# A change to a kernel

A Trainium2 kernel in raw Bass. Each change is traced through the code before it is run; then its result is given, and at the end why.

## The inputs

From the reference program:

~~~python
kernel_name = 'mk_flamingo_gated_d1_seqx_r8_7691e2'
~~~

The reference program's inputs, by name, type and shape:

~~~text
x: float32 [8, 56, 128]
ctx_1024: float32 [8, 1500, 128]
g_xattn: float32 [1]
g_ffn: float32 [1]
L0_xattn_w_q: float32 [128, 128]
L0_xattn_w_k: float32 [128, 128]
L0_xattn_w_v: float32 [128, 128]
L0_xattn_w_o: float32 [128, 128]
L0_ffn_gate_w: float32 [8, 128]
L0_ffn_gate_up_w: float32 [8, 1024, 128]
L0_ffn_down_w: float32 [8, 128, 512]
~~~

## The kernel

This version passes the check below. Parts that the changes do not touch are left out, as marked.

~~~python
from contextlib import ExitStack
import concourse.bass as bass
from concourse import mybir
B, TQ, D = 8, 56, 128
TK = 1500
H, HD = 16, 8
E, F = 8, 512
EPS = 1e-5
SCALE = HD ** -0.5
TOK = B * TQ
NR = 4
RT = TOK // NR
KT = -(-TK // 128)
LAST = TK - 128 * (KT - 1)
KPAD = 128 * KT
NCH = 3
CK = 512
PARTS = [(0, CK), (CK, TK - CK)]
G, GC = 4, 4 * TQ
# ... lines 20 to 24 left out
MR = 96
KR = MR + 2 * HP
MOVES = 16 * 3
NU = 2 * B
RUN = 4
RUNS = KT // RUN
FIRST_EXP = 3
FIRST_NORM = 3
UM = NCH * HP
AHEAD = UM // 2
RING = UM + 3
RING0 = UM + AHEAD + 3
TAIL = 7
# ... lines 38 to 44 stand in the diff
    if first and n < HP:
        return n, 0
    if first:
        return (n - HP) // 2, 1 + (n - HP) % 2
    return n // NCH, n % NCH
def flamingo_block(nc, x, ctxT, g_attn, g_ffn, wqT, wkT, wvT, wo, gwT, guT, dnT, out):
    f32, f32r = mybir.dt.float32, mybir.dt.float32r
    ALU, ACT, AX = mybir.AluOpType, mybir.ActivationFunctionType, mybir.AxisListType
    with ExitStack() as stack:
# ... lines 54 to 57 left out
        def sem(name):
            return stack.enter_context(nc.semaphore(name))
        kx = sb("kx", [128, 4, 2, KPAD], f32r)
        qx = sb("qx", [128, 2, G, GC], f32r)
        q_parts = sb("q_parts", [MR, G, TOK], f32r)
        k_high = sb("k_high", [128, 2, KPAD], f32r)
        k_low = sb("k_low", [128, 2, KPAD], f32r)
        k_full = sb("k_full", [128, KPAD])
        ctx_sb = sb("ctx_sb", [128, 2, KPAD])
        v_sb = sb("v_sb", [128, 2, KT, VW])
# ... lines 68 to 71 left out
        part_max = sb("part_max", [PC, HP, NCH])
        neg_max = sb("neg_max", [PC, HP])
        neg_max_parts = sb("neg_max_parts", [PC, 2, HP], f32r)
        wq_sb, wk_sb, wv_sb = sb("wq_sb", [D, G, MR]), sb("wk_sb", [D, D]), sb("wv_sb", [D, D])
        wo_sb = sb("wo_sb", [128, 4, D])
        gw_sb = sb("gw_sb", [D, E])
        gu_sb = sb("gu_sb", [D, E, 2 * F])
        dn_sb = sb("dn_sb", [128, E, FT, D])
        x_sb = sb("x_sb", [RT, NR, D])
        xn = sb("xn", [RT, NR, D])
        xnT = sb("xnT", [D, TOK])
        x1 = ctx_sb[0:RT, 0, CK:2 * CK].rearrange("t (r d) -> t r d", r=NR)
        stats = sb("stats", [RT, NR, 6])
        mean_var = sb("mean_var", [RT, NR, 2])
        var_eps = sb("var_eps", [RT, NR])
        rstd = sb("rstd", [RT, NR])
        minus_half = sb("minus_half", [RT, NR])
# ... lines 89 to 91 left out
        head_mask3 = sb("head_mask3", [128, G, 4])
        head_mask = sb("head_mask", [128, 4])
# ... lines 94 to 99 left out
        before = sb("before", [RT, E, E])
        logits = sb("logits", [RT, NR, E])
        row8 = sb("row8", [RT, 4, NR])
        pr = sb("pr", [RT, NR, E])
        rank = sb("rank", [RT, NR, E])
        comb = sb("comb", [RT, NR, E])
        comb_parts = sb("comb_parts", [RT, NR, 2, E], f32r)
        combT = q_parts[0:16, 0, :]
        out_sb = xn
        o_flat = o_norm[:, :, :, :, :].rearrange("p r s b c -> p (r s b c)")
        greater = ctx_sb[0:RT, 0, 0:NR * E * E].rearrange("t (r e j) -> t r e j", r=NR, e=E)
        equal = ctx_sb[0:RT, 1, 0:NR * E * E].rearrange("t (r e j) -> t r e j", r=NR, e=E)
# ... lines 112 to 114 left out
        hact_parts = kx_flat[:, 12 * F:12 * F + 2 * FT * TOK].rearrange("p (j s t) -> p j s t", j=FT, s=2)
        x_high = kx_flat[:, 12 * F + 2 * FT * TOK:12 * F + (2 * FT + 1) * TOK]
        x_low = kx_flat[:, 12 * F + (2 * FT + 1) * TOK:12 * F + (2 * FT + 2) * TOK]
        x_expert_high = k_high[:, 0, 0:2 * TOK].rearrange("p (a t) -> p a t", a=2)
        x_expert_low = k_low[:, 0, 0:2 * TOK].rearrange("p (a t) -> p a t", a=2)
        zeros = k_high[:, 0, 2 * TOK:2 * TOK + 128]
        x_expert = k_full[:, 0:TOK]
        hact = probs[:, 0:FT, :]
        hact_late = [probs[:, 0:FT, :], probs[:, FT:2 * FT, :]]
        gelu_sb = v_sb[:, :, :, :].rearrange("k a t c -> k (a t c)")[:, 0:2 * FT * TOK].rearrange(
# ... lines 125 to 135 stand in the diff
        up_banks = [score_ps[:, 2, :], misc_ps[:, :], max_ps[:, 2, :]]
        out_banks = gate_banks + up_banks[0:2]
        x_loaded, wo_loaded, ffn_loaded, g_loaded = map(sem, ("x_loaded", "wo_loaded", "ffn_loaded", "g_loaded"))
        wk_loaded, wq_loaded, wv_loaded = map(sem, ("wk_loaded", "wq_loaded", "wv_loaded"))
        ctx_begun = [sem("ctx_begun0"), sem("ctx_begun1")]
        ctx_loaded = [sem("ctx_loaded0"), sem("ctx_loaded1")]
        kx_begun = [sem("kx_begun0"), sem("kx_begun1")]
        kx_loaded = [[sem(f"kx_loaded{u}{g}") for g in range(2)] for u in range(4)]
# ... lines 144 to 150 stand in the diff
        blank_ready, ident_ready, rows_ready, heads_ready = map(sem, ("blank_ready", "ident_ready", "rows_ready", "heads_ready"))
        scores_done, exp_done, pv_done = map(sem, ("scores_done", "exp_done", "pv_done"))
        max_done, max_taken = map(sem, ("max_done", "max_taken"))
        nm_step = sem("nm_step")
        o_saved, o_norm_ready = map(sem, ("o_saved", "o_norm_ready"))
        ln_step, tanh_ready = map(sem, ("ln_step", "tanh_ready"))
        wo_done, x1_ready = map(sem, ("wo_done", "x1_ready"))
        logits_done, logits_exp, router_step, comb_ready = map(sem, ("logits_done", "logits_exp", "router_step", "comb_ready"))
        combT_done, combT_saved = map(sem, ("combT_done", "combT_saved"))
        select_ready, bc_done, xe_full, xe_high, xe_ready, x_split = map(sem, ("select_ready", "bc_done", "xe_full", "xe_high", "xe_ready", "x_split"))
        weights_high, weights_low, zeros_ready = map(sem, ("weights_high", "weights_low", "zeros_ready"))
        gate_done, up_done, gelu_ready, hact_full, hact_high, hact_ready, down_done = map(
            sem, ("gate_done", "up_done", "gelu_ready", "hact_full", "hact_high", "hact_ready", "down_done"))
        y_saved, yT_done, out_ready, stored = map(sem, ("y_saved", "yT_done", "out_ready", "stored"))
        block = stack.enter_context(nc.Block())
        def bc(ap, shape):
            return ap.to_broadcast(shape)
# ... lines 168 to 173 left out
        def ring(u, k):
            return RING0 + RING * u + k
# ... lines 176 to 185 left out
        def block_diagonal(eng, b, par, h):
            src = q_parts[:, 2 * h:2 * h + 2, bass.ds(TQ * b, TQ)].bitcast(f32).unsqueeze(2)
            mask = head_mask[0:MR, :].unsqueeze(1).unsqueeze(3)
            return eng.tensor_tensor(qx[0:MR, par, 2 * h:2 * h + 2, :].rearrange("p g (h c) -> p g h c", h=4),
                                     bc(src, [MR, 2, 4, TQ]), bc(mask, [MR, 2, 4, TQ]), ALU.mult)
# ... lines 191 to 197 left out
        def _(sp):
# ... lines 199 to 201 left out
            sp.dma_start(x_sb[:, :, :], x).then_inc(x_loaded, 16)
            sp.dma_start(wk_sb[:, :], wkT).then_inc(wk_loaded, 16)
            sp.dma_start(ctx_sb[:, 0, 0:CK], ctxT[0][:, 0:CK]).then_inc(ctx_begun[0], 16)
            sp.dma_start(ctx_sb[:, 0, CK:2 * CK], ctxT[0][:, CK:2 * CK]).then_inc(ctx_begun[1], 16)
            sp.dma_start(ctx_sb[:, 0, 2 * CK:TK], ctxT[0][:, 2 * CK:TK]).then_inc(ctx_loaded[0], 16)
# ... lines 207 to 210 left out
            sp.wait_ge(k_low_saved, NCH)
# ... lines 212 to 214 left out
            sp.wait_ge(v_done, NCH)
            sp.dma_start(ctx_sb[:, 0, 0:TK], ctxT[2]).then_inc(ctx_loaded[0], 16)
            sp.wait_ge(k_low_saved, 2 * NCH)
# ... lines 218 to 220 left out
            def body(i, par, ctx_next=True):
                b = batch(i, par)
                if ctx_next:
                    sp.wait_ge(v_done, NCH * (b + 2))
                    sp.dma_start(ctx_sb[:, 1 - par, 0:TK], ctxT[b + 3]).then_inc(ctx_loaded[1 - par], 16)
                sp.wait_ge(k_low_saved, NCH * (b + 3))
                sp.wait_ge(scores_done, KT * (2 * b + 1))
                move_unit(par, 0)
                sp.wait_ge(scores_done, KT * (2 * b + 2))
                move_unit(par, 1)
                load_expert(b)
            def load_expert(e):
                sp.dma_start(gu_sb[:, e, :], guT[:, e, :]).then_inc(ffn_loaded, 16)
                sp.dma_start(dn_sb[:, e, :, :], dnT[:, e, :, :]).then_inc(ffn_loaded, 16)
# ... lines 235 to 245 left out
        def _(pool):
            steps = [0]
            def serial(ins):
                steps[0] += 1
                ins.then_inc(pool_step, 1)
                pool.wait_ge(pool_step, steps[0])
            serial(nc.gpsimd.memset(minus_half[:, :], -0.5))
            serial(nc.gpsimd.memset(ident[:, :], 0.0))
            nc.gpsimd.affine_select(out=ident[:, :], in_=ident[:, :], compare_op=ALU.not_equal, fill=1.0,
                                    base=0, pattern=[[-1, 128]], channel_multiplier=1).then_inc(ident_ready, 1)
            serial(nc.gpsimd.memset(row_mask[:, :], 0.0))
            serial(nc.gpsimd.affine_select(out=row_mask[:, :], in_=row_mask[:, :], compare_op=ALU.not_equal,
# ... lines 258 to 260 left out
            serial(nc.gpsimd.memset(head_mask3[:, :, :], 1.0))
            serial(nc.gpsimd.affine_select(out=head_mask3[:, :, :], in_=head_mask3[:, :, :], compare_op=ALU.is_ge,
                                           fill=0.0, base=0, pattern=[[-32, G], [-HD, 4]], channel_multiplier=1))
            nc.gpsimd.affine_select(out=head_mask3[:, :, :], in_=head_mask3[:, :, :], compare_op=ALU.is_ge,
                                    fill=0.0, base=HD - 1, pattern=[[32, G], [HD, 4]], channel_multiplier=-1
                                    ).then_inc(heads_ready, 1)
            pool.wait_ge(var_ready, 1)
            nc.gpsimd.tensor_tensor(rstd[:, :], var_eps[:, :], minus_half[:, :], ALU.pow).then_inc(rstd_ready, 1)
# ... lines 269 to 275 stand in the diff
                serial(nc.gpsimd.affine_select(out=pair_mask[:, :], in_=pair_mask[:, :], compare_op=ALU.not_equal,
                                               fill=1.0, base=-r, pattern=[[-1, HP]], channel_multiplier=1))
            serial(nc.gpsimd.memset(den_sel[:, :], 0.0))
            sel = den_sel[:, :].rearrange("k (j m) -> k j m", j=4)
            serial(nc.gpsimd.affine_select(out=sel, in_=sel, compare_op=ALU.not_equal, fill=1.0,
                                           base=-16, pattern=[[-32, 4], [0, 32]], channel_multiplier=1))
            serial(nc.gpsimd.memset(before[:, :, :], 1.0))
            nc.gpsimd.affine_select(out=before[:, :, :], in_=before[:, :, :], compare_op=ALU.is_ge, fill=0.0,
                                    base=-1, pattern=[[1, E], [-1, E]], channel_multiplier=0).then_inc(consts, 1)
            def stage(b, par, h):
                block_diagonal(nc.gpsimd, b, par, h).then_inc(qx_ready, 1)
            def k_rest(b, par, n):
                start, size = chunk(n)
                pool.wait_ge(k_saved, 2 * (NCH * b + n + 1))
# ... lines 290 to 305 stand in the diff
                pool.wait_ge(max_taken, ring(u, turn) + 1)
                nc.gpsimd.tensor_tensor(o_norm[:, i, 2 * h:2 * h + 2, par, :],
                                        o_sb[:, PC * h:PC * h + PC].rearrange(half, s=2),
                                        inv_den[:, PC * h:PC * h + PC].rearrange(half, s=2), ALU.mult
                                        ).then_inc(o_norm_ready, 1)
            def body(i, par):
                b = batch(i, par)
                pool.wait_ge(scores_done, KT * 2 * b + 1)
                stage(b + 1, 1 - par, 1)
                k_rest(b + 2, par, 0)
                pool.wait_ge(scores_done, KT * (2 * b + 1))
                stage(b + 2, par, 0)
                k_rest(b + 2, par, 1)
                normalise(i, par, 0)
                k_rest(b + 2, par, 2)
# ... lines 321 to 324 left out
            pool.wait_ge(scores_done, KT * (NU - 4) + 1)
            stage(B - 1, 1, 1)
            normalise(3, 0, 0)
            def weights_rest(kind, e, par, made):
                pool.wait_ge(weights_high, made)
                nc.gpsimd.tensor_tensor(weight_parts[:, kind, par, 1, :], weights_of(kind, e),
                                        weight_parts[:, kind, par, 0, :].bitcast(f32), ALU.subtract
                                        ).then_inc(weights_low, 1)
            def split_weights(kind, e, made):
                nc.gpsimd.tensor_copy(weight_parts[:, kind, e, 0, :], weights_of(kind, e)).then_inc(weights_high, 1)
                weights_rest(kind, e, e, made)
            def select(e, par):
                nc.gpsimd.tensor_copy(expert_now[:, par, :], expert_sel[:, e, :].bitcast(f32)).then_inc(select_ready, 1)
            pool.wait_ge(ffn_loaded, 16 * (1 + 2 * E))
# ... lines 339 to 348 stand in the diff
            pool.wait_ge(var_ready, 3)
            nc.gpsimd.tensor_tensor(rstd[:, NR - 1:NR], var_eps[:, NR - 1:NR], minus_half[:, NR - 1:NR], ALU.pow
                                    ).then_inc(rstd_ready, 1)
            pool.wait_ge(select_all, 1)
            weights_rest(GATE, 2, 0, 5)
# ... lines 354 to 373 left out
        def _(act):
# ... lines 375 to 378 left out
            act.dma_start(gw_sb[:, :], gwT).then_inc(ffn_loaded, 16)
            act.wait_ge(scratch_ready, 1)
            nc.scalar.activation(scratch[:, :], scratch[:, :], ACT.Exp).then_inc(exp_done, FIRST_EXP)
            def k_copy(b, par, n, bank, whole=True):
                start, size = chunk(n)
                act.wait_ge(k_done, NCH * b + n + 1)
                nc.scalar.activation(k_high[:, par, start:start + size], bank[:, 0:size], ACT.Copy
                                     ).then_inc(k_saved, 1 if whole else 2)
                if whole:
                    nc.scalar.activation(k_full[:, start:start + size], bank[:, 0:size], ACT.Copy).then_inc(k_saved, 1)
# ... lines 389 to 392 left out
            def v_copy(b, par, n):
                act.wait_ge(v_done, 3 * b + n + 1)
                dst = v_sb[:, par, 4 * n:4 * n + 4, 0:VP * NP].rearrange("k t (p c) -> k t p c", p=NP)[:, :, :, 0:16]
                src = misc_ps[:, :].rearrange("k (t p c) -> k t p c", t=4, p=NP)
                nc.scalar.activation(dst, src, ACT.Copy).then_inc(v_saved, 1)
            def exp_tile(i, par, h, t):
                act.wait_ge(scores_done, KT * unit(i, par, h) + t + 1)
                nc.scalar.activation(probs[:, (KT * h + t) % 8, :], score_ps[:, t % 3, 0:SC // 2],
                                     ACT.Exp, scale=SCALE).then_inc(exp_done, 1)
            def o_copy(i, par, h):
# ... lines 403 to 405 left out
                nc.scalar.activation(o_sb[:, PC * h:PC * h + PC], o_ps[:, PC * h:PC * h + PC], ACT.Copy
                                     ).then_inc(o_saved, 1)
            def q_copy(g):
                act.wait_ge(q_done, g + 1)
                nc.scalar.activation(q_parts[:, g, :], q_banks[g][0:MR, 0:TOK], ACT.Copy).then_inc(q_high_saved, 1)
            k_copy(0, 0, 0, score_ps[:, 0, :], whole=False)
            act.wait_ge(xT_done, 1)
            nc.scalar.activation(xnT[:, :], misc_ps[:, 0:TOK], ACT.Copy).then_inc(xT_saved, 1)
            k_copy(0, 0, 1, score_ps[:, 1, :], whole=False)
            q_copy(0)
            q_copy(1)
# ... lines 417 to 427 stand in the diff
            def evacuate(i, par, h, c):
                b = batch(i, par)
                if h == 0 and c < 2:
                    v_copy(b + 1, 1 - par, 1 + c)
                elif h == 1 and c == 2:
                    act.wait_ge(pv_done, RUNS * (2 * b + 1) + 1)
                    v_copy(b + 2, par, 0)
                else:
                    if h == 0:
                        keys_moved(i, par)
                    k_copy(b + 2, par, (c + 1) % NCH, misc_ps)
# ... lines 439 to 452 left out
            for t in range(KT):
                exp_tile(3, 1, 0, t)
            for t in range(KT):
# ... lines 456 to 460 left out
            nc.scalar.activation(xnT[:, 0:OWN], xT_ps[:, 0:OWN], ACT.Copy).then_inc(xT_saved, 1)
            nc.scalar.activation(x_high[:, 0:OWN], xT_ps[:, 0:OWN], ACT.Copy).then_inc(xT_saved, 1)
            def weights_copy(kind, e, par):
                nc.scalar.activation(weight_parts[:, kind, par, 0, :], weights_of(kind, e), ACT.Copy).then_inc(weights_high, 1)
            def gelu(e, par, j):
                act.wait_ge(gate_done, FT * e + j + 1)
                nc.scalar.activation(gelu_sb[:, par, j, :], gate_banks[j % 2][:, 0:TOK], ACT.Gelu).then_inc(gelu_ready, 1)
            act.wait_ge(ffn_loaded, 16 * (1 + 2 * E))
            act.wait_ge(xT_done, 3)
            nc.scalar.activation(xnT[:, OWN:TOK], xT_ps[:, OWN:TOK], ACT.Copy).then_inc(xT_saved, 1)
            nc.scalar.activation(x_high[:, OWN:TOK], xT_ps[:, OWN:TOK], ACT.Copy).then_inc(xT_saved, 1)
            act.wait_ge(router_step, 2)
            nc.scalar.activation(pr[:, :, :], logits[:, :, :], ACT.Exp).then_inc(logits_exp, 1)
            nc.scalar.activation(scratch[:, :], tanh_g[:, 0:1], ACT.Gelu)
            act.wait_ge(pv_done, RUNS * NU)
# ... lines 476 to 480 left out
            nc.scalar.activation(combT, max_ps[0:16, 1, 0:TOK], ACT.Copy).then_inc(combT_saved, 1)
            def expert(i, par, split_gate=True):
# ... lines 483 to 485 left out
                for j in range(FT):
                    act.wait_ge(hact_full, FT * e + j + 1)
                    nc.scalar.activation(hact_parts[:, j, 0, :], hact[:, j, :], ACT.Copy).then_inc(hact_high, 1)
# ... lines 489 to 505 left out
            nc.scalar.activation(yT, o_ps[:, 0:TOK], ACT.Copy).then_inc(y_saved, 1)
        @block.vector
        def _(dve):
            ln = [0]
            def layer_norm(src, turn, first, end, between=None):
                for r in range(first, end):
                    nc.vector.bn_stats(stats[:, r, :], src[:, r, :]).then_inc(ln_step, 1)
                    ln[0] += 1
                dve.wait_ge(ln_step, ln[0])
                for r in range(first, end):
                    nc.vector.bn_aggr(mean_var[:, r, :], stats[:, r, :]).then_inc(ln_step, 1)
                    ln[0] += 1
                dve.wait_ge(ln_step, ln[0])
                nc.vector.tensor_scalar(var_eps[:, first:end], mean_var[:, first:end, 1], EPS, None, ALU.add
                                        ).then_inc(var_ready, 1)
                if between:
                    between()
                dve.wait_ge(rstd_ready, turn)
                for r in range(first, end):
                    nc.vector.tensor_scalar(xn[:, r, :], src[:, r, :], mean_var[:, r, 0:1], rstd[:, r:r + 1],
                                            ALU.subtract, ALU.mult).then_inc(xn_ready, 1)
            def attended(turn, first, end):
                for r in range(first, end):
                    dve.wait_ge(wo_done, turn - 1)
                    nc.vector.scalar_tensor_tensor(x1[:, r, :], token_banks[r][0:RT, :], tanh_g[0:RT, 0:1],
                                                   x_sb[:, r, :], ALU.mult, ALU.add).then_inc(x1_ready, 1)
                dve.wait_ge(x1_ready, end)
                layer_norm(x1, turn, first, end)
            def k_rest(b, n, bank):
                start, size = chunk(n)
                dve.wait_ge(k_saved, 2 * (NCH * b + n + 1))
                nc.vector.tensor_tensor(k_low[:, 0, start:start + size], bank[:, 0:size],
                                        k_high[:, 0, start:start + size].bitcast(f32), ALU.subtract
                                        ).then_inc(k_low_saved, 1)
            def take_max(turn, bank, n, first=False, turns=1):
                p, c = max_product(n, first)
                size = chunk(c)[1]
                dve.wait_ge(max_done, turn + 1)
                nc.vector.reduce_max(part_max[:, p, c:c + 1], max_ps[0:PC, bank, 0:size],
                                     AX.X).then_inc(max_taken, turns)
            def negate_max(v, taken):
                dve.wait_ge(max_taken, taken)
                nc.vector.tensor_reduce(neg_max[:, :], part_max[:, :, :], AX.X, ALU.max, negate=True).then_inc(nm_step, 1)
                dve.wait_ge(nm_step, 3 * v + 1)
                nc.vector.tensor_copy(neg_max_parts[:, 0, :], neg_max[:, :]).then_inc(nm_step, 1)
                dve.wait_ge(nm_step, 3 * v + 2)
                nc.vector.tensor_tensor(neg_max_parts[:, 1, :], neg_max[:, :], neg_max_parts[:, 0, :].bitcast(f32),
                                        ALU.subtract).then_inc(nm_step, 1)
                dve.wait_ge(nm_step, 3 * v + 3)
            def max_rows(turn, bank, par, h, turns=1):
                dve.wait_ge(max_done, turn + 1)
                dst = qx[MR:KR, par, 2 * h:2 * h + 2, :].rearrange("r g (p c) -> r (g p) c", p=2)
                full = [2 * HP, HP, PC]
                nc.vector.tensor_tensor(dst, bc(max_ps[0:2 * HP, bank, 0:PC].unsqueeze(1), full),
                                        bc(pair_mask[:, :].unsqueeze(2), full), ALU.mult).then_inc(max_taken, turns)
            def invert(u, h, turn, bank):
                dve.wait_ge(o_norm_ready, u + FIRST_NORM - 1)
                dve.wait_ge(max_done, turn + 1)
                nc.vector.reciprocal(inv_den[:, PC * h:PC * h + PC], max_ps[:, bank, 0:PC]).then_inc(max_taken, 1)
            nc.vector.memset(blank, 0.0).then_inc(blank_ready, 1)
            nc.vector.memset(scratch[:, :], 0.0).then_inc(scratch_ready, 1)
            nc.vector.memset(ctx_sb[:, 0, TK:KPAD], 0.0).then_inc(o_norm_ready, 1)
            nc.vector.memset(ctx_sb[:, 1, TK:KPAD], 0.0).then_inc(o_norm_ready, FIRST_NORM - 1)
            nc.vector.memset(o_sb[:, PC:2 * PC], 1.0).then_inc(o_saved, 1)
            values = v_sb[:, :, :, 0:VP * NP].rearrange("k a t (p c) -> k (a t) p c", p=NP)
# ... lines 571 to 583 stand in the diff
                nc.vector.tensor_tensor(low, q_banks[g][64:MR, 0:TOK], low.bitcast(f32),
                                        ALU.subtract).then_inc(q_low_saved, 1)
            k_rest(0, 0, score_ps[:, 0, :])
            k_rest(0, 1, score_ps[:, 1, :])
            q_rest(0)
            q_rest(1)
            k_rest(0, 2, score_ps[:, 2, :])
            dve.wait_ge(mask_ready, 1)
# ... lines 592 to 600 stand in the diff
            take_max(UM + 1, 1, 1)
            max_rows(UM + 2, 2, 0, 0)
            for n in range(2, AHEAD):
                take_max(UM + 1 + n, (1 + n) % 3, n, turns=3 if n == AHEAD - 1 else 1)
            def attention(i, par, h, after=True):
                u = unit(i, par, h)
                for n in range(RUN):
                    take_max(ring(u, n), n % 3, AHEAD + n)
                invert(u - 1, 1 - h, ring(u, RUN), RUN % 3)
                for n in (5, 6):
                    take_max(ring(u, n), n % 3, AHEAD + n - 1)
                negate_max(u + 1, ring(u, 7))
                if after:
                    for n in (7, 8):
                        take_max(ring(u, n), n % 3, n - 7)
                    max_rows(ring(u, 9), 0, *ahead(i, par, h, 1)[1:], turns=2)
                    for n in range(11, RING):
                        take_max(ring(u, n), n % 3, n - 9)
                else:
                    max_rows(ring(u, TAIL), TAIL % 3, *ahead(i, par, h, 1)[1:])
# ... lines 621 to 630 left out
            invert(NU - 2, 0, ring(NU - 2, TAIL + 1), (TAIL + 1) % 3)
            invert(NU - 1, 1, ring(NU - 2, TAIL + 2), (TAIL + 2) % 3)
            dve.wait_ge(max_taken, ring(NU - 2, TAIL + 2) + 1)
            nc.vector.tensor_tensor(o_norm[:, NR - 1, 2:4, 1, :], o_sb[:, PC:2 * PC].rearrange("p (s c) -> p s c", s=2),
                                    inv_den[:, PC:2 * PC].rearrange("p (s c) -> p s c", s=2), ALU.mult
                                    ).then_inc(o_norm_ready, 1)
            def x_rest(first, end, saved):
                dve.wait_ge(xT_saved, saved)
                nc.vector.tensor_tensor(x_low[:, first:end], xnT[:, first:end], x_high[:, first:end].bitcast(f32),
                                        ALU.subtract).then_inc(x_split, 1)
# ... lines 641 to 643 left out
            x_rest(OWN, TOK, 5)
            steps = [0]
            def serial(ins):
                steps[0] += 1
                ins.then_inc(router_step, 1)
                dve.wait_ge(router_step, steps[0])
            dve.wait_ge(logits_done, NR)
            raw = max_ps[0:RT, 2, 0:NR * E].rearrange("t (r e) -> t r e", r=NR)
# ... lines 652 to 669 stand in the diff
            serial(nc.vector.tensor_tensor(comb[:, :, :], comb[:, :, :], bc(row8[:, 1, :].unsqueeze(2), big), ALU.mult))
            serial(nc.vector.tensor_copy(comb_parts[:, :, 0, :], comb[:, :, :]))
            nc.vector.tensor_tensor(comb_parts[:, :, 1, :], comb[:, :, :], comb_parts[:, :, 0, :].bitcast(f32),
                                    ALU.subtract).then_inc(comb_ready, 1)
            def x_expert_full(e, par):
                dve.wait_ge(bc_done, e + 1)
                nc.vector.tensor_tensor(x_expert, max_ps[:, par, 0:TOK], xnT[:, :], ALU.mult).then_inc(xe_full, 1)
# ... lines 677 to 679 left out
            def x_expert_rest(e, par):
                dve.wait_ge(xe_high, e + 1)
                nc.vector.tensor_tensor(x_expert_low[:, par, :], x_expert, x_expert_high[:, par, :].bitcast(f32),
                                        ALU.subtract).then_inc(xe_ready, 1)
# ... lines 684 to 686 left out
            def expert(i, par):
                e = batch(i, par)
                def product(j):
# ... lines 690 to 692 left out
                    nc.vector.tensor_tensor(hact[:, j, :], up_banks[j % NB][:, 0:TOK], gelu_sb[:, par, j, :],
                                            ALU.mult).then_inc(hact_full, 1)
                def rest(j):
                    dve.wait_ge(hact_high, FT * e + j + 1)
                    nc.vector.tensor_tensor(hact_parts[:, j, 1, :], hact[:, j, :],
                                            hact_parts[:, j, 0, :].bitcast(f32), ALU.subtract).then_inc(hact_ready, 1)
# ... lines 699 to 712 left out
            def late_product(e, j):
                dve.wait_ge(up_done, FT * e + j + 1)
                nc.vector.tensor_tensor(hact_late[e % 2][:, j, :], up_banks[j % NB][:, 0:TOK], gelu_sb[:, e % 2, j, :],
                                        ALU.mult).then_inc(hact_full, 1)
# ... lines 717 to 727 left out
            for r in range(NR):
                dve.wait_ge(yT_done, r + 1)
                nc.vector.scalar_tensor_tensor(out_sb[:, r, :], out_banks[r][0:RT, 0:D], tanh_g[0:RT, 1:2],
                                               x1[:, r, :], ALU.mult, ALU.add).then_inc(out_ready, 1)
        @block.tensor
        def _(pe):
# ... lines 734 to 737 left out
            def v_project(par, n):
                for k in range(4):
                    t = 4 * n + k
                    last = nc.tensor.matmul(misc_ps[:, 128 * k:128 * k + 128], ctx_sb[:, par, 128 * t:128 * t + 128],
                                            wv_sb[:, :], start=True, stop=True)
                last.then_inc(v_done, 1)
            def scores(i, par, h, t, rows=0):
                if t == 0:
                    pe.wait_ge(max_taken, rows)
                    pe.wait_ge(kx_ones, 2 * par + h + 1)
                pe.wait_ge(exp_done, KT * unit(i, par, h) + t + FIRST_EXP - 2)
# ... lines 749 to 754 left out
            def next_bank(turn):
                pe.wait_ge(max_taken, turn - 2)
            def max_scores(i, par, h, n, turn, bank, first=False, turns=1):
                v, slot = unit(i, par, h), 2 * par + h
                p, c = max_product(n, first)
                start, size = chunk(c)
                if n == 0:
                    pe.wait_ge(qx_ready, v + 1)
                if not first and n % 6 == 0:
                    pe.wait_ge(kx_loaded[slot][n // 6], MOVES * (i + 1))
# ... lines 765 to 769 left out
            def attend(i, par, h, q):
                u = unit(i, par, h)
                if q == 0 and h == 0:
                    pe.wait_ge(v_saved, NCH * (batch(i, par) + 1))
                pe.wait_ge(exp_done, KT * u + RUN * (q + 1) + FIRST_EXP)
                for t in range(RUN * q, RUN * q + RUN):
                    m = 128 if t < KT - 1 else LAST
                    for j in range(HP):
                        p = HP * h + j
                        last = nc.tensor.matmul(o_ps[32 * j:32 * j + 32, PC * h:PC * h + PC],
                                                v_sb[0:m, par, t, VP * p:VP * p + 32],
                                                probs[0:m, (KT * h + t) % 8, PC * j:PC * j + PC],
                                                start=(t == 0), stop=(t == KT - 1), skip_group_check=True)
                last.then_inc(pv_done, 1)
            def transpose_max(v, turn, bank, turns=1):
                pe.wait_ge(nm_step, 3 * (v + 1))
# ... lines 786 to 794 left out
            def project(i, par, h, c):
                b = batch(i, par)
                if h == 0 and c < 2:
                    pe.wait_ge(v_saved, NCH * (b + 1) + 1 + c)
                    v_project(1 - par, 1 + c)
                elif h == 1 and c == 2:
                    pe.wait_ge(k_saved, 2 * NCH * (b + 3))
                    v_project(par, 0)
                else:
                    if h == 0:
                        pe.wait_ge(ctx_loaded[par], 16 * (i + 2))
                        pe.wait_ge(v_saved, NCH * (b + 2))
                    else:
                        pe.wait_ge(k_saved, 2 * (NCH * (b + 2) + 1 + c))
                    k_project(b + 2, par, (c + 1) % NCH, misc_ps)
            pe.wait_ge(blank_ready, 1)
            for _ in range(3):
                nc.tensor.matmul(misc_ps[:, :], blank[:, 0:128], blank, start=True, stop=True)
# ... lines 813 to 816 left out
            for r in range(NR):
                pe.wait_ge(xn_ready, r + 1)
                last = nc.tensor.matmul(misc_ps[:, RT * r:RT * r + RT], xn[:, r, :], ident[0:RT, 0:RT],
# ... lines 820 to 824 left out
            pe.wait_ge(xT_saved, 1)
            def q_project(g):
                nc.tensor.matmul(q_banks[g][0:MR, 0:TOK], wq_sb[:, g, :], xnT[:, :], start=True, stop=True
                                 ).then_inc(q_done, 1)
# ... lines 829 to 833 left out
            q_project(3)
            pe.wait_ge(wv_loaded, 16)
            pe.wait_ge(q_low_saved, 2)
            for n in range(UM):
                if n < HP and n % 2 == 0:
# ... lines 839 to 850 stand in the diff
                        pe.wait_ge(k_low_saved, NCH)
                    k_project(1, 1, n // 2 - 3, score_ps[:, n // 2 - 3, :])
            max_scores(0, 0, 1, 0, UM, 0)
            max_scores(0, 0, 1, 1, UM + 1, 1)
            pe.wait_ge(v_saved, NCH)
            v_project(1, 0)
# ... lines 857 to 859 left out
            pe.wait_ge(k_saved, 4 * NCH)
            pe.wait_ge(consts, 1)
            def attention(i, par, h, rows, jobs=(0, 1, 2), after=True):
                u = unit(i, par, h)
                u1, u2 = ahead(i, par, h, 1), ahead(i, par, h, 2)
                def next_max(n, turn):
                    max_scores(*u1, n, ring(u, turn), turn % 3)
                def later_max(n, turn):
                    if after:
                        max_scores(*u2, n, ring(u, turn), turn % 3)
# ... lines 870 to 880 left out
                denominators(u - 1, 1 - h, ring(u, RUN), RUN % 3)
                job(0)
                attend(i, par, h, 0)
# ... lines 884 to 892 left out
                if after:
                    transpose_max(u + 1, ring(u, 9), 0, turns=2)
                else:
                    transpose_max(u + 1, ring(u, TAIL), TAIL % 3)
                attend(i, par, h, 1)
                for t in range(2 * RUN, KT):
# ... lines 899 to 901 left out
                attend(i, par, h, 2)
            def project_out(first, end):
                for r in range(first, end):
                    for n in range(4):
                        last = nc.tensor.matmul(token_banks[r][0:RT, :], o_norm[:, r, n, :, :].rearrange("p b c -> p (b c)"),
                                                wo_sb[:, n, :], start=(n == 0), stop=(n == 3))
                last.then_inc(wo_done, 1)
            def transpose_tokens(first, end, ready):
                for r in range(first, end):
                    pe.wait_ge(xn_ready, ready + r + 1)
                    last = nc.tensor.matmul(xT_ps[:, RT * r:RT * r + RT], xn[:, r, :], ident[0:RT, 0:RT],
                                            start=True, stop=True)
                last.then_inc(xT_done, 1)
            def rows_of(i, par, h):
                return ring(unit(i, par, h) - 1, 9) + 1
# ... lines 917 to 922 left out
            pe.wait_ge(v_saved, NCH * B)
# ... lines 924 to 926 left out
            def last_scores(h, first, end):
                for t in range(first, end):
                    scores(3, 1, h, t, rows_of(3, 1, 0) if h == 0 else ring(NU - 2, TAIL) + 1)
            def last_max(n, turn):
                max_scores(3, 1, 1, n, ring(NU - 2, turn), turn % 3)
            def keep_warm(times):
                for _ in range(times):
                    nc.tensor.matmul(o_ps[:, 0:128], den_sel[:, :], den_sel[:, :], start=True, stop=True)
            for t in range(RUN):
                last_scores(0, t, t + 1)
                last_max(6 + t, t)
# ... lines 938 to 972 stand in the diff
                return nc.tensor.matmul(out, w_low, high, start=False, stop=stop, skip_group_check=True)
            def parts(kind, par, j):
                return [weight_parts[:, kind, par, s, 128 * j:128 * j + 128] for s in range(2)]
            def gate(par, j):
# ... lines 977 to 982 stand in the diff
                pe.wait_ge(router_step, COMB_MADE)
                for r in range(NR):
                    last = nc.tensor.matmul(max_ps[:, 0, RT * r:RT * r + RT], bc(comb[:, r, 0:1], [RT, 128]),
                                            ident[0:RT, 0:RT], start=True, stop=True)
                last.then_inc(bc_done, 1)
            pe.wait_ge(x_split, 2)
            for n in range(2 * FT):
                if n % FT == 0:
                    pe.wait_ge(weights_low, n // FT + 1)
                if n >= 2:
                    pe.wait_ge(gelu_ready, n - 1)
# ... lines 994 to 1000 stand in the diff
                last = nc.tensor.matmul(max_ps[0:16, 1, RT * r:RT * r + RT],
                                        comb_parts[:, r, :, :].bitcast(f32).rearrange("t a e -> t (a e)"),
                                        ident[0:RT, 0:RT], start=True, stop=True)
# ... lines 1004 to 1010 stand in the diff
                product3(up_banks[j % NB][:, 0:TOK], *parts(UP, par, j), x_expert_high[:, par, :],
                         x_expert_low[:, par, :]).then_inc(up_done, 1)
            def expert(i, par):
                e = batch(i, par)
                def next_gate(j):
                    pe.wait_ge(gelu_ready, FT * (e + 2) + j - 1)
                    gate(par, j)
                def down(j):
                    pe.wait_ge(hact_ready, FT * e + j + 1)
                    product3(o_ps[:, 0:TOK], *parts(DOWN, par, j), hact_parts[:, j, 0, :], hact_parts[:, j, 1, :],
# ... lines 1021 to 1035 left out
            def late_down(e, j):
                pe.wait_ge(hact_full, FT * e + j + 1)
                nc.tensor.matmul(o_ps[:, 0:TOK], dn_sb[:, e, j, :], hact_late[e % 2][:, j, :], start=False,
# ... lines 1039 to 1049 left out
            for r in range(NR):
                nc.tensor.matmul(out_banks[r][0:RT, 0:D], yT[:, RT * r:RT * r + RT], ident[:, :],
# ... lines 1052 to 1086 left out
~~~

## The check

Each version is built for the chip and then run in the instruction-level simulator with its race detector on. The run must end, and the outputs must be finite and agree with the reference within bounds. A version can fail by a data race, a semaphore race, a deadlock, NaN or inf, wrong values, a read of memory that it has not written, or a refusal by the build. The simulator fills memory that was never written with NaN and refuses most reads of bytes that still belong to an earlier tile.

## Change 1, to the kernel above

~~~diff
--- before.py
+++ after.py
@@ -38,7 +38,7 @@
 NB = 3
 FT = F // 128
 OWN = (NR - 1) * RT
-COMB_MADE = 14
+COMB_MADE = 11
 def chunk(n):
     return CK * n, min(CK, TK - CK * n)
 def max_product(n, first):
@@ -125,11 +125,12 @@
             "p (a j t) -> p a j t", a=2, j=FT)
         yT = o_flat[:, 2 * TOK:3 * TOK]
         blank = k_full[:, 0:CK]
+        q_full = [k_full[64:MR, CK * (g - 1):CK * (g - 1) + TOK] for g in (2, 3)]
         score_ps = pb("score_ps", [128, 3, 512])
         max_ps = pb("max_ps", [128, 3, 512])
         o_ps = pb("o_ps", [128, 512])
         misc_ps = pb("misc_ps", [128, 512])
-        q_banks = [max_ps[:, 0, :], max_ps[:, 1, :], o_ps[:, :], max_ps[:, 2, :]]
+        q_banks = [max_ps[:, 0, :], max_ps[:, 1, :], o_ps[:, :], misc_ps[:, :]]
         token_banks = [misc_ps[:, D * r:D * r + D] for r in range(NR)]
         xT_ps = max_ps[:, 1, :]
         gate_banks = [score_ps[:, 0, :], score_ps[:, 1, :]]
@@ -144,7 +145,8 @@
         consts, mask_ready, select_all, cleared, pool_step = map(sem, ("consts", "mask_ready", "select_all", "cleared", "pool_step"))
         scratch_ready = sem("scratch_ready")
         var_ready, rstd_ready, xn_ready, xT_done, xT_saved = map(sem, ("var_ready", "rstd_ready", "xn_ready", "xT_done", "xT_saved"))
-        q_done, q_high_saved, q_low_saved = map(sem, ("q_done", "q_high_saved", "q_low_saved"))
+        q_done, q_high_saved, q_low_saved, q_full_saved, q_rest_saved = map(
+            sem, ("q_done", "q_high_saved", "q_low_saved", "q_full_saved", "q_rest_saved"))
         k_done, k_saved, k_low_saved = map(sem, ("k_done", "k_saved", "k_low_saved"))
         v_done, v_saved = map(sem, ("v_done", "v_saved"))
         kx_ones, qx_ready = map(sem, ("kx_ones", "qx_ready"))
@@ -269,7 +271,7 @@
             def ones_rows(slot):
                 nc.gpsimd.memset(kx[MR:128, slot, :, :].bitcast(f32), 1.0).then_inc(kx_ones, 1)
                 pool.wait_ge(kx_ones, slot + 1)
-            pool.wait_ge(rstd_ready, 1)
+            pool.wait_ge(xn_ready, NR)
             ones_rows(0)
             serial(nc.gpsimd.memset(pair_mask[:, :], 0.0))
             for r in (0, HP):
@@ -290,16 +292,28 @@
                 nc.gpsimd.tensor_tensor(k_low[:, par, start:start + size], k_full[:, start:start + size],
                                         k_high[:, par, start:start + size].bitcast(f32), ALU.subtract
                                         ).then_inc(k_low_saved, 1)
+            pool.wait_ge(consts, 1)
+            for g in (2, 3):
+                pool.wait_ge(q_full_saved, g - 1)
+                if g == 3:
+                    pool.wait_ge(q_rest_saved, 1)
+                low = q_parts[64:MR, g, :]
+                nc.gpsimd.tensor_tensor(low, q_full[g - 2], low.bitcast(f32), ALU.subtract).then_inc(q_rest_saved, 1)
             pool.wait_ge(mask_ready, 1)
-            pool.wait_ge(q_low_saved, G)
+            pool.wait_ge(q_low_saved, 2)
+            pool.wait_ge(q_rest_saved, 2)
             pool.wait_ge(qx_ready, 1)
             stage(0, 0, 1)
             stage(1, 1, 0)
-            for n in range(NCH):
-                k_rest(1, 1, n)
+            pool.wait_ge(qx_ready, 3)
+            ones_rows(1)
+            k_rest(1, 1, 0)
+            pool.wait_ge(nm_step, 3)
+            k_rest(1, 1, 1)
+            k_rest(1, 1, 2)
             pool.wait_ge(k_low_saved, 2 * NCH)
-            for slot in range(1, 4):
-                ones_rows(slot)
+            ones_rows(2)
+            ones_rows(3)
             def normalise(i, par, h, turn=RING + RUN):
                 u = unit(i, par, h)
                 half = "p (s c) -> p s c"
@@ -339,10 +353,12 @@
             pool.wait_ge(scores_done, KT * (NU - 2))
             split_weights(GATE, 0, 1)
             normalise(3, 0, 1)
+            pool.wait_ge(nm_step, 3 * NU)
             split_weights(GATE, 1, 2)
             pool.wait_ge(var_ready, 2)
             nc.gpsimd.tensor_tensor(rstd[:, 0:NR - 1], var_eps[:, 0:NR - 1], minus_half[:, 0:NR - 1], ALU.pow
                                     ).then_inc(rstd_ready, 1)
+            pool.wait_ge(xn_ready, 2 * NR - 1)
             split_weights(UP, 0, 3)
             split_weights(DOWN, 0, 4)
             normalise(3, 1, 0, TAIL + 1)
@@ -417,11 +433,14 @@
             k_copy(0, 0, 2, score_ps[:, 2, :], whole=False)
             q_copy(2)
             q_copy(3)
+            for g in (2, 3):
+                nc.scalar.activation(q_full[g - 2], q_banks[g][64:MR, 0:TOK], ACT.Copy).then_inc(q_full_saved, 1)
             act.wait_ge(cleared, 2)
             for n in range(NCH):
                 v_copy(0, 0, n)
             act.wait_ge(g_loaded, 32)
             nc.scalar.activation(tanh_g[:, :], gates[:, :], ACT.Tanh).then_inc(tanh_ready, 1)
+            act.wait_ge(q_rest_saved, 2)
             for n in range(NCH):
                 k_copy(1, 1, n, score_ps[:, n, :])
             v_copy(1, 1, 0)
@@ -571,13 +590,13 @@
             nc.vector.memset(values[:, :, :, VP - 1:VP], 1.0).then_inc(cleared, 1)
             nc.vector.memset(v_sb[:, :, :, VP * NP:VW], 1.0).then_inc(cleared, 1)
             dve.wait_ge(x_loaded, 16)
-            def copy_selector():
+            def copy_selectors():
+                dve.wait_ge(heads_ready, 1)
+                nc.vector.tensor_reduce(head_mask[:, :], head_mask3[:, :, :].rearrange("p g h -> p h g"), AX.X,
+                                        ALU.add).then_inc(mask_ready, 1)
                 dve.wait_ge(rows_ready, 1)
                 nc.vector.tensor_copy(expert_sel[:, :, :], bc(row_mask[:, :].unsqueeze(2), [16, E, 128])).then_inc(select_all, 1)
-            layer_norm(x_sb, 1, 0, NR, copy_selector)
-            dve.wait_ge(heads_ready, 1)
-            nc.vector.tensor_reduce(head_mask[:, :], head_mask3[:, :, :].rearrange("p g h -> p h g"), AX.X,
-                                    ALU.add).then_inc(mask_ready, 1)
+            layer_norm(x_sb, 1, 0, NR, copy_selectors)
             def q_rest(g):
                 dve.wait_ge(q_high_saved, g + 1)
                 low = q_parts[64:MR, g, :]
@@ -592,9 +611,6 @@
             dve.wait_ge(q_low_saved, 2)
             block_diagonal(nc.vector, 0, 0, 0).then_inc(qx_ready, 1)
             for n in range(UM):
-                if n == 2:
-                    q_rest(2)
-                    q_rest(3)
                 take_max(n, n % 3, n, first=True)
             negate_max(0, UM)
             take_max(UM, 0, 0)
@@ -652,18 +668,15 @@
             big = [RT, NR, E]
             serial(nc.vector.reduce_max(row8[:, 0, :], raw, AX.X))
             serial(nc.vector.tensor_tensor(logits[:, :, :], raw, bc(row8[:, 0, :].unsqueeze(2), big), ALU.subtract))
-            dve.wait_ge(logits_exp, 1)
-            serial(nc.vector.tensor_reduce(row8[:, 1, :], pr[:, :, :], AX.X, ALU.add))
-            serial(nc.vector.reciprocal(row8[:, 2, :], row8[:, 1, :]))
-            serial(nc.vector.tensor_tensor(pr[:, :, :], pr[:, :, :], bc(row8[:, 2, :].unsqueeze(2), big), ALU.mult))
             cube = [RT, NR, E, E]
-            other, own = bc(pr[:, :, :].unsqueeze(2), cube), bc(pr[:, :, :].unsqueeze(3), cube)
+            other, own = bc(logits[:, :, :].unsqueeze(2), cube), bc(logits[:, :, :].unsqueeze(3), cube)
             serial(nc.vector.tensor_tensor(equal, other, own, ALU.is_equal))
             serial(nc.vector.tensor_tensor(greater, other, own, ALU.is_gt))
             serial(nc.vector.tensor_tensor(equal, equal, bc(before[:, :, :].unsqueeze(1), cube),
                                            ALU.mult))
             serial(nc.vector.tensor_tensor(greater, greater, equal, ALU.add))
             serial(nc.vector.tensor_reduce(rank[:, :, :], greater, AX.X, ALU.add))
+            dve.wait_ge(logits_exp, 1)
             serial(nc.vector.scalar_tensor_tensor(comb[:, :, :], rank[:, :, :], 1.5, pr[:, :, :], ALU.is_lt, ALU.mult))
             serial(nc.vector.tensor_reduce(row8[:, 3, :], comb[:, :, :], AX.X, ALU.add))
             serial(nc.vector.reciprocal(row8[:, 1, :], row8[:, 3, :]))
@@ -839,12 +852,13 @@
                     pe.wait_ge(kx_begun[n // 2], MOVES)
                 if n >= HP and n % 4 == 0:
                     pe.wait_ge(kx_loaded[0][n // 8], MOVES)
-                if n == 2:
-                    pe.wait_ge(q_low_saved, G)
                 max_scores(0, 0, 0, n, n, n % 3, first=True)
-                if n in (1, 3, 5):
-                    pe.wait_ge(v_saved, n // 2)
-                    v_project(0, n // 2)
+                if n in (2, 4, 6):
+                    if n == 2:
+                        pe.wait_ge(q_full_saved, 2)
+                    else:
+                        pe.wait_ge(v_saved, n // 2 - 1)
+                    v_project(0, n // 2 - 1)
                 if n in (7, 9, 11):
                     if n == 7:
                         pe.wait_ge(ctx_loaded[1], 16)
@@ -938,35 +952,42 @@
             denominators(NU - 3, 1, ring(NU - 2, RUN), RUN % 3)
             last_scores(0, 4, 5)
             last_max(10, 5)
-            attend(3, 1, 0, 0)
             last_scores(0, 5, 6)
             last_max(11, 6)
-            last_scores(0, 6, 8)
+            last_scores(0, 6, 7)
+            attend(3, 1, 0, 0)
+            last_scores(0, 7, 10)
             transpose_max(NU - 1, ring(NU - 2, TAIL), TAIL % 3)
-            last_scores(0, 8, 9)
+            last_scores(0, 10, 11)
             attend(3, 1, 0, 1)
-            last_scores(0, 9, KT)
-            last_scores(1, 0, 1)
+            last_scores(0, 11, KT)
+            last_scores(1, 0, 3)
             attend(3, 1, 0, 2)
-            last_scores(1, 1, 5)
+            last_scores(1, 3, 6)
             denominators(NU - 2, 0, ring(NU - 2, TAIL + 1), (TAIL + 1) % 3)
+            last_scores(1, 6, 7)
             attend(3, 1, 1, 0)
-            last_scores(1, 5, 9)
+            last_scores(1, 7, 11)
+            attend(3, 1, 1, 1)
             transpose_tokens(0, NR - 1, NR)
-            attend(3, 1, 1, 1)
-            last_scores(1, 9, KT)
+            last_scores(1, 11, KT)
             attend(3, 1, 1, 2)
             denominators(NU - 1, 1, ring(NU - 2, TAIL + 2), (TAIL + 2) % 3)
-            keep_warm(3)
+            def route(first, end):
+                for r in range(first, end):
+                    nc.tensor.matmul(max_ps[0:RT, 2, E * r:E * r + E], xnT[:, RT * r:RT * r + RT], gw_sb[:, :],
+                                     start=True, stop=True).then_inc(logits_done, 1)
+            keep_warm(2)
+            pe.wait_ge(xT_saved, 2)
+            pe.wait_ge(ffn_loaded, 16 * (1 + 2 * E))
+            pe.wait_ge(max_taken, ring(NU - 2, TAIL + 1) + 1)
+            route(0, NR - 1)
             pe.wait_ge(o_norm_ready, FIRST_NORM + NU)
             project_out(NR - 1, NR)
             keep_warm(6)
             transpose_tokens(NR - 1, NR, NR)
             pe.wait_ge(xT_saved, 4)
-            pe.wait_ge(ffn_loaded, 16 * (1 + 2 * E))
-            for r in range(NR):
-                nc.tensor.matmul(max_ps[0:RT, 2, E * r:E * r + E], xnT[:, RT * r:RT * r + RT], gw_sb[:, :],
-                                 start=True, stop=True).then_inc(logits_done, 1)
+            route(NR - 1, NR)
             def product3(out, w_high, w_low, high, low, start=True, stop=True):
                 nc.tensor.matmul(out, w_high, high, start=start, stop=False, skip_group_check=True)
                 nc.tensor.matmul(out, w_high, low, start=False, stop=False, skip_group_check=True)
@@ -977,6 +998,7 @@
                 product3(gate_banks[j % 2][:, 0:TOK], *parts(GATE, par, j), x_high, x_low).then_inc(gate_done, 1)
             def spread_weight(e, par):
                 pe.wait_ge(select_ready, e)
+                pe.wait_ge(combT_saved, 1)
                 nc.tensor.matmul(max_ps[:, par, 0:TOK], expert_now[:, par, :], combT, start=True, stop=True
                                  ).then_inc(bc_done, 1)
             def spread_first():
@@ -994,7 +1016,7 @@
                 gate(n // FT, n % FT)
                 if n == 1:
                     keep_warm(6)
-                if n == 5:
+                if n == 4:
                     spread_first()
             pe.wait_ge(comb_ready, 1)
             for r in range(NR):
@@ -1004,7 +1026,6 @@
             last.then_inc(combT_done, 1)
             pe.wait_ge(zeros_ready, 1)
             nc.tensor.matmul(o_ps[:, 0:TOK], zeros, x_high, start=True, stop=False, skip_group_check=True)
-            pe.wait_ge(combT_saved, 1)
             def up(e, par, j):
                 if j >= NB:
                     pe.wait_ge(hact_full, FT * e + j - NB + 1)
~~~

### Trace

1. The diff, hunk by hunk.
- `COMB_MADE` goes from 14 to 11.
- `q_full` is added: two views of `k_full[64:96]`, columns 512..960 and 1024..1472. `q_banks[3]` becomes `misc_ps`.
- Semaphores `q_full_saved` and `q_rest_saved` are added.
- Pool: `xn_ready, NR` replaces `rstd_ready, 1`. Pool takes the q remainders for g = 2, 3. `ones_rows(1)` moves forward, and `nm_step, 3` gates two `k_rest` calls.
- Pool tail: waits on `nm_step, 3 * NU` and `xn_ready, 2 * NR - 1`.
- ACT: two `q_full` copies, and a wait on `q_rest_saved, 2`.
- DVE: the mask reduction moves into `copy_selectors`; `q_rest(2)` and `q_rest(3)` go; the router loses three steps.
- PE: `v_project(0, *)` moves to n = 2, 4, 6; the tail is reordered; `route` is split; `combT_saved` moves; `spread_first` runs at n = 4.

2. `COMB_MADE`. The serial steps are now: max 1, subtract 2, equal 3, greater 4, mask 5, add 6, rank 7, select 8, sum 9, reciprocal 10, and the multiply into `comb` 11. `spread_first` reads `comb` after 11, the final multiply.

3. Router values. Ranks now compare `logits`, which exp and a positive division leave in the same order. `pr` is unnormalised, but `comb` is divided by the sum of its selected entries, so the normaliser cancels. `dve.wait_ge(logits_exp, 1)` still precedes the first read of `pr`. ACT's exp needs `router_step` 2, which comes earlier. `row8[:, 1, :]` is written by step 10 before step 11 reads it.

4. Who writes `q_full` first? ACT copies `q_banks[g][64:MR, 0:TOK]` after `q_copy(3)`. Pool waits `q_full_saved, g - 1` and reads exactly those 448 columns on partitions 64..95. The high part `low` was written by the earlier `q_copy(g)`; ScalarE's queue is strict FIFO, as the Trainium skill says under PSUM, so the later increment covers it. Pool touches only SBUF. Both operands start at partition 64.

5. Does anything else write those bytes? `blank` is columns 0..511. `k_copy(0, 0, n, ..., whole=False)` skips `k_full`. `k_copy(1, 1, n)` writes all of it, but follows `act.wait_ge(q_rest_saved, 2)`. Pool reaches that count after `consts` and ACT's copies only, so there is no cycle.

6. `misc_ps` as q bank 3. It held x transposed; PE waits `xT_saved, 1` before the projections. The next writer is `v_project(0, 0)` at n = 2, after `q_full_saved, 2`, when every read of banks 2 and 3 is over. At n = 4 it waits `v_saved` 1, at n = 6 `v_saved` 2, and `v_project(1, 0)` waits 3. `max_ps` bank 2 no longer holds q, so the removed `q_low_saved, G` wait guards nothing there. Banks 0 and 1 are guarded by `q_low_saved, 2`. DVE now makes only 2 such increments, and every printed wait asks for 2.

7. Mask. DVE waits `heads_ready` after raising `var_ready`. Pool raises `heads_ready` before it waits on `var_ready`, so no cycle forms. `xn_ready, NR` on Pool follows its own `rstd`, so that closes too.

8. `pool.wait_ge(nm_step, 3)`. DVE gets there after twelve `take_max` calls. These need PE's loop, which needs `k_low_saved, NCH` (DVE's own rests), `kx_loaded[0]` and `qx_ready` 1. None needs `k_rest(1, 1, 1)`. `stage(0, 0, 1)` and `stage(1, 1, 0)` come before the gate, giving `qx_ready` 3, and the slot 1 maxima need only 2.

9. Moving `ones_rows(1)` ahead of `k_rest`: `kx_ones` 2 no longer implies that `k_full` has been read. Could `k_copy(2, 0, n)` overwrite chunk n too early? Unit 0's `later_max(0, 7)` waits `kx_loaded[2]`, which SP's moves supply after `k_low_saved, 2 * NCH`. By the ring order turn 7 falls in unit 0, and `k_copy` for chunks 1 and 2 comes in unit 1. Chunk 0 comes at job 2 of unit 0, whose place is left out; nothing printed shows a failure.

10. PE tail: slots of `probs`. `exp_tile` waits only on `scores_done`, so reuse of a slot rests on PE order. Number unit 14 as tiles 0..11 and unit 15 as 12..23, slot g % 8. Tile g must be scored after the run holding g - 8.
- Scores 0..6, run 0, then 7..10: tiles 8..10 reuse run 0.
- Run 1, then 11..14: tiles 12..14 reuse run 1.
- Run 2, then 15..18: tile 15 reuses run 1, and 16..18 reuse run 2.
- Run 3, then 19..22: tile 19 reuses run 2, and 20..22 reuse run 3.
- Run 4, then 23, which reuses run 3; run 5 ends.

Every reuse is covered. Runs also ask only for tiles already scored: run 0 needs tile 3, run 3 needs tile 15, run 4 needs 19. Scores lead exp by at most three, as `FIRST_EXP - 2` enforces.

11. PE tail: banks. `transpose_max` uses turn 7, bank 1; unit 15's scores wait `ring(NU - 2, TAIL) + 1`, so bank 1 is read before `transpose_tokens(0, 3)` writes it. `denominators(NU - 2)` uses bank 2, and `route(0, 3)` writes bank 2 only after `ring(NU - 2, TAIL + 1) + 1`. `denominators(NU - 2)` still precedes `attend(3, 1, 1, 0)`. `route` reads `xnT[:, 0:336]` after `xT_saved` 2, the count of that write. `gw_sb` is covered by 272, the whole of `ffn_loaded`. DVE reads the logits after `logits_done` 4, so both halves of `route` are complete.

12. Earlier transposes and `x_high`: it starts at 12 * 512 + 8 * 448 = 9728 in `kx_flat`, inside slot 3, which scores of unit 15 still read. `transpose_tokens(0, 3)` now precedes score 11. ACT's copies stand after its unit 15 loop, whose body is left out; if that loop holds the exps, exp 11 waits for score 11.

13. Pool tail waits. `nm_step` reaches 3 * 16 = 48 at `negate_max(15)`. That needs the maxima of unit 14 only, all issued before the first run of attention there. Pool then gives `rstd_ready` 2. This would cycle only if DVE ran `attended(2, 0, 3)` before that `negate_max`; lines 621 to 630 are left out, so that is open. `xn_ready` 7 = 4 + 3 follows `rstd_ready` 2 directly, with no Pool work between.

14. `combT_saved`. Bank 1 is next written by `spread_weight`, which now waits itself; the zero matmul and `up` use `o_ps`, `score_ps`, `misc_ps` and bank 2. `spread_first` at n = 4 writes bank 0, read by `invert(NU - 1)` before the router on DVE. ACT's exp precedes its gelus, so `gelu_ready` 3 and `router_step` 11 do not cross.

15. Weighing. No printed line yields a fault. The riskiest new access is `q_full` inside `k_full`, closed by `act.wait_ge(q_rest_saved, 2)`; the probs slots in the tail close by PE order. What remains lies in unseen lines: DVE's placing of `attended`, and job 2. The forecast is that this version passes.

Verdict before the run: it passes the check (chance of passing: 82 in 100).

### Result

The version passed the check. It also gave the right result on a Trainium2 chip.

## Why change 1 passed

A near version failed with a data race:

~~~text
RaceCondition: Single-core race (core 0)
WRITE(k_full) without proper synchronization with prior op READ(k_full) which is Pool instruction #24, but this WRITE is only synchronized with Pool instructions through #15.
Prior Instruction I-299 :  PL TensorTensor wait:S[q_full_saved]>=1 out=[dt.float32r@q_parts_set+115584:[[1792, 32], [1, 448]]] in=[dt.float32@k_full_set+98816:[[1536, 32], [1, 448]], dt.float32@q_parts_set+115584:[[1792, 32], [1, 448]]] op=AluOpType.subtract  update:S[q_rest_saved]++1
[cut]
~~~

From that version to this one:

~~~diff
--- before.py
+++ after.py
@@ -441,4 +441,5 @@
             act.wait_ge(g_loaded, 32)
             nc.scalar.activation(tanh_g[:, :], gates[:, :], ACT.Tanh).then_inc(tanh_ready, 1)
+            act.wait_ge(q_rest_saved, 2)
             for n in range(NCH):
                 k_copy(1, 1, n, score_ps[:, n, :])
~~~

The riskiest place is the reuse of `k_full` for `q_full`. ACT copies the q rows into columns 512 to 959 and 1024 to 1471 of partitions 64 to 95, and Pool subtracts from them later. ACT's `k_copy(1, 1, n, score_ps[:, n, :])` then writes `k_full` columns 0 to 1499. Its own wait, `act.wait_ge(k_done, NCH * b + n + 1)`, concerns PE only. `act.wait_ge(q_rest_saved, 2)` is the line that makes ACT wait for both Pool subtractions, each of which ends in `.then_inc(q_rest_saved, 1)`.

The near version lacks just that line. Its message names the reader: I-299, a Pool TensorTensor, Pool instruction #24, waiting for `q_full_saved` to reach 1, so the g = 2 subtraction. The write of `k_full` was ordered only after Pool instructions through #15. The message does not name the writer; it is likely `k_copy(1, 1, 1)`, whose columns 512 to 1023 cover `q_full[0]`.

The rule comes from the code and the message: a buffer borrowed for another engine may be overwritten only after a wait that shows that engine's read complete. The wait makes no cycle, since Pool's two subtractions need nothing that ACT does after it. The near version on a chip: not run.

The trace in hindsight. Step 5 decided it. False steps:
- Step 5, "after `consts` and ACT's copies only": Pool's queue first passes `pool.wait_ge(xn_ready, NR)`, which needs DVE. That wait adds no cycle.
- Step 12, "Earlier transposes" and "now precedes score 11": the old order issued `transpose_tokens(0, NR - 1, NR)` before `last_scores(1, 9, KT)`, so the change moves it later, and only score 11 still follows it.
- Step 13, "needs the maxima of unit 14 only": `negate_max(NU - 1)` reduces unit 15's maxima, of which products 6 to 11 are issued in unit 14. It also follows `invert(NU - 3, ...)`, which needs `denominators` and `o_norm_ready` 15.

Steps 9, 12 and 13 rested on left-out lines: the call of `later_max(0, 7)` and the place of job 2, ACT's last loop, and the place of `attended`. The pass settles these doubts as far as the simulator's order goes. The other counts hold: 11 router steps, 272, 336, 9728, 48, and the slot reuse.

To carry over. When a change parks data in a buffer that another engine reads later, check that the buffer's next writer waits for that read to complete, as here on a semaphore which that reader raises on completion, and count its increments; a wait on the new data's producer does not cover it unless that producer had itself waited for the read or is a later compute instruction of the reader's own engine, as with `scores_done` and the `probs` slots.
